# A change to a kernel

A Trainium2 kernel in raw Bass. Each change is traced through the code before it is run; then its result is given, and at the end why.

## The inputs

The reference program's inputs, by name, type and shape:

~~~text
x: float32 [16, 512, 128]
adj: float32 [512, 512]
L0_gnn_Wg0: float32 [128, 128]
L0_gnn_bg0: float32 [128]
L0_gnn_Wg1: float32 [128, 128]
L0_gnn_bg1: float32 [128]
L0_gnn_Wih: float32 [4, 512, 128]
L0_gnn_Whh: float32 [4, 512, 128]
L0_gnn_bih: float32 [4, 512]
L0_gnn_bhh: float32 [4, 512]
L1_gnn_alpha_train: float32 [512]
L1_gnn_w: float32 [128, 128]
L1_gnn_d: float32 [128]
L1_gnn_fc_in_w: float32 [128, 128]
L1_gnn_fc_in_b: float32 [128]
L2_gnn_W1: float32 [128, 128]
L2_gnn_b1: float32 [128]
L2_gnn_W2: float32 [128, 128]
L2_gnn_b2: float32 [128]
L3_gnn_W_lin: float32 [128, 128]
L3_gnn_W_val: float32 [128, 128]
L3_gnn_a: float32 [4, 32]
L3_gnn_W_out: float32 [128, 128]
L3_gnn_src: int32 [256]
L3_gnn_dst: int32 [256]
~~~

## The kernel

This version passes the check below. Parts that the changes do not touch are left out, as marked.

~~~python
from contextlib import ExitStack
import concourse.bass as bass
from concourse import mybir
F32 = mybir.dt.float32
I32 = mybir.dt.int32
ALU = mybir.AluOpType
ACT = mybir.ActivationFunctionType
AX = mybir.AxisListType
ds = bass.ds
P = 128
N = 512
C = N // P
B = 16
D = 128
TINY = 1e-30
HOUSE = N - 2
class Link:
    def __init__(self, eng, sem, lag=0):
        self.eng, self.sem, self.lag, self.n = eng, sem, lag, 0
    def __call__(self, ins):
        self.n += 1
        ins.then_inc(self.sem, 1)
        if self.n > self.lag:
            self.eng.wait_ge(self.sem, self.n - self.lag)
    def start(self, ins):
        self.n += 1
        ins.then_inc(self.sem, 1)
    def wait(self, back=0):
        self.eng.wait_ge(self.sem, self.n - back)
    def flush(self):
        self.eng.wait_ge(self.sem, self.n)
    def now(self, ins):
        self.n += 1
        ins.then_inc(self.sem, 1)
        self.flush()
    def restart(self):
        self.eng.sem_clear(self.sem)
        self.n = 0
def magnitude(dve, out, x):
    return dve.scalar_tensor_tensor(out=out, in0=x, scalar=-1.0, in1=x, op0=ALU.mult, op1=ALU.max)
def take(eng, sem, n=1):
    eng.wait_ge(sem, n)
    eng.sem_inc(sem, -n)
def allocators(nc, ctx):
    def sb(name, shape, dt=F32):
        return ctx.enter_context(nc.sbuf_tensor(name, shape, dt))
    def ps(name, shape, dt=F32):
        return ctx.enter_context(nc.psum_tensor(name, shape, dt))
    def sem(name):
        return ctx.enter_context(nc.semaphore(name))
    return sb, ps, sem
def laplacian(nc, k, adj, x, ins):
    with ExitStack() as ctx:
        sb, ps, sem = allocators(nc, ctx)
# ... lines 55 to 74 left out
            def get(to, name, view):
                sp.dma_start(to, view(ins[name])).then_inc(k.weights_loaded, 16)
# ... lines 77 to 96 left out
        def _(pool):
            link = Link(pool, pool_link)
            link(pool.memset(k.ones[:], 1.0))
            pool.affine_select(out=k.ident[:], in_=k.ones[:], compare_op=ALU.is_equal, fill=0.0, base=0,
                               pattern=[[-1, P]], channel_multiplier=1).then_inc(consts, 1)
            pool.iota(k.iota[:], pattern=[[1, N]], base=0, channel_multiplier=0,
                      allow_small_or_imprecise_dtypes=True).then_inc(consts, 1)
            pool.iota(k.node[:], pattern=[[P, C]], base=0, channel_multiplier=1,
                      allow_small_or_imprecise_dtypes=True).then_inc(consts, 1)
# ... lines 106 to 121 left out
        def _(act):
            act.wait_ge(deg_ready, 1)
            act.activation(sums[:, 5, :], sums[:, 4, :], ACT.Sqrt).then_inc(root_ready, 1)
# ... lines 125 to 165 left out
NB = 32
DELTA = 2.0 ** -50
def tridiagonal(nc, k):
    with ExitStack() as ctx:
        sb, ps, sem = allocators(nc, ctx)
        BF16 = mybir.dt.bfloat16
        PARTS = 3
        A = sb("A", [P, C, N])
# ... lines 174 to 176 left out
        first = sb("first", [P, C, N])
# ... lines 178 to 194 left out
        side = sb("side", [P, C])
# ... lines 196 to 236 left out
        pos = {}
        def window(c, start, steps):
            return vwv[:, c].rearrange("p j t -> p (j t)")[:, 8 + start:8 + start + 4 * steps]
        def norm_of(n):
            return totals[:, 2:4] if n >= 3 else change[:, 0, 0:2]
        @block.vector
        def _(dve):
            did = [0]
            def mark(ins, *name):
                did[0] += 1
                ins.then_inc(dve_did, 1)
                pos[name] = did[0]
            def after(*name):
                dve.wait_ge(dve_did, pos[name])
            def after_all():
                dve.wait_ge(dve_did, did[0])
# ... lines 253 to 277 left out
            def split(p, c0):
                if c0 == C - 1:
                    return
                o = c0 * P
                n_casts = sum(2 * (C - pc0) for pp, _, _, pc0 in panels if pp < p and pc0 < C - 1)
                for i, r in enumerate(range(c0, C)):
                    dve.wait_ge(cast_ready, n_casts + i + 1)
                    mark(dve.tensor_tensor(rest[:, r, o:N], A[:, r, o:N], parts[:, 0, r, o:N], ALU.subtract), "rest", p, r)
                for i, r in enumerate(range(c0, C)):
                    dve.wait_ge(cast_ready, n_casts + (C - c0) + i + 1)
                    mark(dve.tensor_tensor(parts[:, 2, r, o:N], rest[:, r, o:N], parts[:, 1, r, o:N], ALU.subtract),
                         "split", p)
            rows_made = [0]
            def step(j, row, c0, last):
# ... lines 292 to 300 left out
                w = vwv[:, c0:C, 2 + j, 1]
                def scaled(out, first_pair, count, by):
                    return dve.tensor_tensor(out.rearrange("p c (j t) -> p c j t", t=2),
                                             vwv[:, c0:C, 2 + first_pair:2 + first_pair + count, 0:2],
                                             by.rearrange("p (j t) -> p j t", t=2).unsqueeze(1).broadcast_to([P, n, count, 2]),
                                             ALU.mult)
                def pair_terms():
                    dve.wait_ge(coef_ready, row - row // NB)
                    mark(scaled(prod[:, c0:C, 0:2 * j], 0, j, coef[:, 0:2 * j]), "prod")
# ... lines 310 to 409 left out
            for p, base, steps, c0 in panels:
# ... lines 411 to 415 left out
                dve.wait_ge(turned_ready, p + 1)
                dve.wait_ge(half_ready, base + steps)
                dve.tensor_copy(vw_t[0:4 * steps, o:N], change[0:4 * steps, 0, o:N]).then_inc(sides_ready, 1)
                if c0 < C - 1:
                    dve.wait_ge(parts_ready, base + steps)
                after_all()
                dve.sem_clear(dve_did)
# ... lines 423 to 443 left out
        def _(pool):
# ... lines 445 to 450 left out
            for t, value in ((k.refl, 0.0), (k.tau, 0.0), (k.off, 0.0), (tiny, TINY * 1e-6)):
                pool.memset(t[:], value).then_inc(set_up, 1)
            for p, base, steps, c0 in panels:
                n = C - c0
                pool.wait_ge(opened, p + 1)
                link(pool.memset(x_rest[:], 0.0))
                for j in range(steps):
# ... lines 458 to 467 left out
                    pool.wait_ge(dve_did, pos["whole", row])
                    pool.tensor_tensor(side[:, c0:C], side[:, c0:C], whole, ALU.add).then_inc(side_ready, 1)
                    if n > 1:
                        pool.wait_ge(x0_ready, row + 1)
# ... lines 472 to 476 left out
        def _(pe):
            def norm(j, c0):
                n = C - c0
                if n >= 3:
                    pe.matmul(norm_of(n), k.ones[:], xx_sum[:], start=True, stop=True).then_inc(norm_ready, 1)
                    return
                for c in range(c0, C):
                    last = pe.matmul(norm_of(n), vwv[:, c, j % 2, 1:2].broadcast_to([P, P]), vwv[:, c, j % 2, 1:3],
                                     start=(c == c0), stop=(c == C - 1))
                last.then_inc(norm_ready, 1)
            def coefs(row, j):
                pe.wait_ge(newest_ready, row - row // NB)
                pe.wait_ge(dve_did, pos["on_pairs", row])
                used = 2 * j + 2 * min(j, 2)
                pe.matmul(coef[:, 0:used], k.ones[:], on_pairs_sum[:, 0:used], start=True, stop=True).then_inc(coef_ready, 1)
            def row_of(row, count):
                c = (row + 1) // P
                pe.matmul(row_e[:, 0:2 * count].rearrange("p (j t) -> p j t", t=2), first[:, c, row:row + 1].broadcast_to([P, P]),
                          vwv[:, c, 2:2 + count, 1:3], start=True, stop=True).then_inc(row_ready, 1)
            def products(c0, rows):
                for r in rows:
                    for c in range(c0, C):
                        for i in range(PARTS):
                            last = pe.matmul(product[:, r, 0:PARTS], parts[:, i, c, r * P:(r + 1) * P], x_parts[:, c, :],
                                             start=(c == c0 and i == 0), stop=(c == C - 1 and i == PARTS - 1))
                return last
            changed = 0
            pe.wait_ge(opened, 1)
            for p, base, steps, c0 in panels:
# ... lines 506 to 542 left out
                o = c0 * P
                pe.wait_ge(vt_ready, base + steps)
                pe.wait_ge(dve_did, pos["w", base + steps - 1])
                for i in range(2):
                    for c in range(c0, C):
# ... lines 548 to 555 left out
            for c in range(C):
                pe.matmul(change[:, 0, c * P:(c + 1) * P], k.ones[:], first[:, c, 0:P], start=True, stop=True)
            pe.matmul(change[:, 1, 0:P], k.ones[:], first[:, 0, P:2 * P], start=True, stop=True).then_inc(set_up, 1)
        @block.scalar
        def _(act):
            def casts(p, c0, where):
                if c0 == C - 1:
                    return
                o = c0 * P
                for r in range(c0, C):
                    if p:
                        act.wait_ge(dve_did, pos["changed", p, r])
                    act.copy(parts[:, 0, r, o:N], A[:, r, o:N]).then_inc(cast_ready, 1)
                for r in range(c0, C):
                    act.wait_ge(dve_did, pos["rest", p, r])
                    act.copy(parts[:, 1, r, o:N], rest[:, r, o:N]).then_inc(cast_ready, 1)
            act.wait_ge(set_up, 5)
            act.wait_ge(opened, 1)
            for p, base, steps, c0 in panels:
                n = C - c0
                casts(p, c0, None)
                for j in range(steps):
                    row = base + j
                    if j == 0:
# ... lines 580 to 583 left out
                    act.activation(root[:], norm_of(n)[:, 0:1], ACT.Sqrt, bias=tiny[:]).then_inc(root_ready, 1)
                    act.copy(vwv[:, c0:C, 1 - j % 2, 2], first[:, c0:C, row + 1]).then_inc(e_ready, 1)
                    act.wait_ge(dve_did, pos["tau", row])
                    act.activation(vwv[:, c0:C, 2 + j, 0:3:2], v[:, c0:C].unsqueeze(2).broadcast_to([P, n, 2]), ACT.Copy,
                                   scale=tau).then_inc(vt_ready, 1)
                    act.wait_ge(vt_ready, row + 1)
                    act.activation(vt_half[:, c0:C], vwv[:, c0:C, 2 + j, 0], ACT.Copy, scale=0.5).then_inc(half_ready, 1)
                    if j + 1 < steps:
                        act.wait_ge(dve_did, pos["ae_old" if j else "ae", row])
                        act.copy(prod_e[:, c0:C, 0], A[:, c0:C, row + 2]).then_inc(column_ready, 1)
                    if n > 1:
                        act.wait_ge(dve_did, pos["x", row + 1])
                        act.copy(x_parts[:, c0:C, 0], vwv[:, c0:C, 1 - j % 2, 1]).then_inc(x0_ready, 1)
                    if j + 1 < steps:
                        c, new = (row + 2) // P, min(j + 1, 2)
                        act.wait_ge(dve_did, pos["w", row])
                        act.activation(on_pairs_sum[:, 2 * j + 2:2 * j + 2 + 2 * new].rearrange("p (j t) -> p j t", t=2),
                                       vwv[:, c, 3 + j - new:3 + j, 1:3], ACT.Copy, scale=first[:, c, row + 1:row + 2])\
                            .then_inc(newest_ready, 1)
                act.wait_ge(turned_ready, p + 1)
                act.copy(wv_t[0:4 * steps, c0 * P:N], change[0:4 * steps, 1, c0 * P:N]).then_inc(sides_ready, 1)
                act.activation(k.off[:, base:base + steps], off_panel[:, 0:steps], ACT.Copy, scale=-1.0)
                act.copy(k.tau[:, base:base + steps], tau_panel[:, 0:steps])
                act.copy(k.refl[:, c0:C, base:base + steps], vwv[:, c0:C, 2:2 + steps, 0])
                act.wait_ge(opened, p + 2)
                act.drain().then_inc(panel_kept, 1)
ROUNDS = 3
CUTS = 15
BLOCK = 8
SPLITS = (N // 32, N // 16, N // 8, N // 4, N // 2)
WEIGHT_LOADS = 23
class Unit:
    def __init__(self, n, s, nb, nw, first, slot, t, gate0):
        self.n, self.s, self.nb, self.nw, self.first, self.slot, self.t, self.gate0 = n, s, nb, nw, first, slot, t, gate0
        self.size = nb * nw
        self.gates = [g for g in range(4) if t or g != 1]
        self.last = t == s - 1
def recurrent_units():
    units, gate = [], 0
    for s, nb in ((1, 1), (2, 2), (3, 2), (4, 4)):
        for i in range(B // nb // 2):
            for t in range(s):
                for slot in range(2):
                    u = Unit(len(units), s, nb, N // s, (2 * i + slot) * nb, slot, t, gate)
                    gate += len(u.gates)
                    units.append(u)
    return units
def eigenvalues_and_recurrence(nc, k):
    L = C * CUTS
    H = N // 2
    BLOCKS = (1 + ROUNDS) * H // BLOCK
    BF16 = mybir.dt.bfloat16
    EXPONENT, TOP = 0x7F800000, 0x7F000000
    BITS = 6
    with ExitStack() as ctx:
        sb, ps, sem = allocators(nc, ctx)
        rows = sb("rows2", [P, 2, H])
        off2 = sb("off2", [P, 2, H])
        span = sb("span", [P, N])
        bound = sb("bound", [P, 1])
        width = sb("width", [P, 1])
        steps = sb("steps", [P, CUTS])
        size2 = sb("size2", [P, 2, 2, L], I32)
        size = sb("size", [P, 2, L], I32)
        poly = sb("poly", [P, 2, 2, BLOCK + 2, L])
        sign = sb("signs", [P, 2, 2, BLOCK + 1, L], BF16)
        agree = sb("agree", [P, 2, BLOCK * L], BF16)
        identb = sb("identb", [P, P], BF16)
        zero = sb("zero", [P, BLOCK * L], BF16)
        count = sb("count", [P, L])
        need = sb("need", [P, C])
        need_row = sb("need_row", [P, N], BF16)
        half_count = sb("half_count", [P, L])
        one = sb("one_bf16", [P, 1], BF16)
        number = sb("number", [P, L])
        whole = sb("whole", [P, 1])
        passed = sb("passed", [P, BITS, N], BF16)
        meet = sb("meet", [P, 4, L])
        fewer = sb("fewer", [P, C, CUTS])
        moved = sb("moved", [P, C])
        wih_t = k.u[:].rearrange("p s (g d) -> p (s g) d", d=D)
        whh_t = k.u_t[:].rearrange("p s (g d) -> p (s g) d", d=D)
        wih = k.h[:, 0:4, :].rearrange("p s (g d) -> p (s g) d", d=D)
        whh = k.h[:, 4:8, :].rearrange("p s (g d) -> p (s g) d", d=D)
        square = k.h[:, 8, :].rearrange("p (i d) -> p i d", d=D)
        stack = k.h[0:36, 9, 0:P]
        spread, hidden = k.adj[:, 0:2, :], k.adj[:, 2:4, :]
        mixed, part = k.vec[:, 0:2, :], k.vec[:, 2:4, :]
        conv_bias = sb("gc_bias", [P, D])
        rowsum = sb("rowsum", [1, N])
        gate = sb("gate", [P, 2, 4, N])
        cell = sb("cell", [P, 2, N])
        squashed = sb("squashed", [P, 2, N])
        state = sb("state", [P, 2, N])
        total = ps("total", [P, N])
        both = ps("both_signs", [P, 2, N])
        lanes = ps("lanes", [P, N])
        ring = ps("gate_ps", [P, 4, N])
        cut = lanes[:, 0:L].rearrange("p (g j) -> p g j", j=CUTS)
        term = lanes[:, L:3 * L].rearrange("p (w l) -> p w l", w=2)
        all_passed = lanes[:, 3 * L:3 * L + C]
# ... lines 685 to 715 left out
        FUNCS = (ACT.Sigmoid, ACT.Sigmoid, ACT.Tanh, ACT.Sigmoid)
        COST_IH = {1: 0.9, 2: 1.2, 3: 1.2, 4: 1.5}
        shares = []
        def windows(u):
            return k.h[:, u.first:u.first + u.nb, u.t:u.t + u.s * (u.nw - 1) + 1:u.s]
        def written(u):
            before = [v.n for v in units if v.s == u.s - 1 and v.last and v.first < u.first + u.nb and u.first < v.first + v.nb]
            return max(before) + 1
        @block.tensor
        def _(pe):
# ... lines 726 to 752 left out
            def convolution():
                for i in range(B + 3):
# ... lines 755 to 762 left out
                    if 0 <= b < B:
# ... lines 764 to 768 left out
                        pe.matmul(ring[:, 1, :], k.w[:, 0, :], spread[:, b % 2, :], start=True, stop=False)
                        pe.matmul(ring[:, 1, :], k.rows[0:1, 0, :], rowsum[:], start=False, stop=True).then_inc(conv_ready[1], 1)
                        yield 1, 1.8
                    b = i - 2
# ... lines 773 to 810 left out
            def background():
                yield from weights()
                yield from convolution()
                yield from recurrence()
# ... lines 815 to 817 left out
            def rows_of(b, way, s):
                return sign[:, b, way, s:s + BLOCK, :].rearrange("p s l -> p (s l)")
# ... lines 820 to 853 left out
        def _(act):
# ... lines 855 to 900 left out
            def squash(u):
                act.wait_ge(cell_ready, u.n + 1)
                act.activation(squashed[:, u.slot, 0:u.size], cell[:, u.slot, 0:u.size], ACT.Tanh).then_inc(tanh_ready, 1)
            def recurrence():
                act.wait_ge(bias_added, 1)
                for u in units:
                    w = (u.s - 1) * 4
                    for p, g in enumerate(u.gates):
                        act.wait_ge(gates_ready, u.gate0 + p + 1)
                        if p == 0 and u.n >= 2:
                            act.wait_ge(state_ready, u.n - 1)
                        act.activation(gate[:, u.slot, g, 0:u.size], ring[:, (u.gate0 + p) % 4, 0:u.size], FUNCS[g],
                                       bias=k.gate_bias[:, w + g:w + g + 1]).then_inc(gates_read, 1)
                        if p == 0 and u.n:
                            squash(units[u.n - 1])
                        yield 1
                squash(units[-1])
            def background():
                yield from weights()
                yield from convolution()
                yield from recurrence()
            work = background()
            pieces = 0
            for j in range(BLOCKS):
                b = j % 2
                take(act, poly_full)
                take(act, sign_free)
                act.activation(sign[:, b], poly[:, b, :, 1:BLOCK + 2, :], ACT.Sign).then_inc(sign_full, 1)
                act.drain().then_inc(poly_free, 1)
                while j and pieces < shares[j - 1]:
                    pieces += next(work)
                take(act, both_full)
                take(act, agree_free)
                act.activation(agree[:], both[:, :, 0:BLOCK * L], ACT.Abs).then_inc(agree_full, 1)
            for n in work:
                pieces += n
        @block.gpsimd
        def _(pool):
            link = Link(pool, pool_link)
            pool.wait_ge(cols_ready, 1)
            pool.tensor_tensor(k.gate_bias[:], k.cols[:, 0:16], k.cols[:, 16:32], ALU.add).then_inc(bias_added, 1)
            pool.wait_ge(bias_ready, 2)
            for b in range(B):
                pool.wait_ge(conv_done[2], b + 1)
                here = mixed[:, b % 2, :].rearrange("p (c d) -> p c d", d=D)
                pool.tensor_tensor(here, here, conv_bias[:].unsqueeze(1).broadcast_to([P, C, D]), ALU.add).then_inc(mixed_ready, 1)
            def state_of(u):
                pool.wait_ge(tanh_ready, u.n + 1)
                og, th = gate[:, u.slot, 3, 0:u.size], squashed[:, u.slot, 0:u.size]
                if u.last:
                    pool.tensor_tensor(windows(u), og.rearrange("p (b w) -> p b w", w=u.nw),
                                       th.rearrange("p (b w) -> p b w", w=u.nw), ALU.mult).then_inc(state_ready, 1)
                else:
                    pool.tensor_tensor(state[:, u.slot, 0:u.size], og, th, ALU.mult).then_inc(state_ready, 1)
            for u in units:
                if u.n:
                    state_of(units[u.n - 1])
                ig, fg, gg, og = (gate[:, u.slot, g, 0:u.size] for g in range(4))
                c, ab = cell[:, u.slot, 0:u.size], part[:, u.slot, 0:u.size]
                pool.wait_ge(gates_read, u.gate0 + len(u.gates))
                if u.n >= 2:
# ... lines 962 to 970 left out
        def _(dve):
# ... lines 972 to 980 left out
            link(magnitude(dve, span[:], k.diag[:]))
            link(magnitude(dve, k.work[:], k.off[:]))
            link(dve.tensor_tensor(span[:], span[:], k.work[:], ALU.add))
            link(dve.tensor_tensor(span[:, 1:N], span[:, 1:N], k.work[:, 0:N - 1], ALU.add))
            link(dve.tensor_reduce(bound[:], span[:], AX.X, ALU.max))
            link(dve.tensor_scalar(bound[:], bound[:], TINY, None, ALU.add))
            link(dve.tensor_scalar(width[:], bound[:], 2.002 / (P * L + 1), None, ALU.mult))
            link(dve.memset(k.lam[:], 0.0))
            link(dve.tensor_scalar(bound[:], bound[:], -1.0007, None, ALU.mult))
            link(dve.tensor_scalar(k.lam[:], k.lam[:], bound[:], None, ALU.add))
            link(dve.tensor_scalar(need[:], k.node[:], -2.0, float(N), ALU.mult, ALU.add))
            link(dve.tensor_scalar(need_row[:], k.iota[:], -1.0, float(H), ALU.mult, ALU.add))
            link(dve.memset(one[:], 1.0))
            link(dve.tensor_scalar(whole[:], k.node[:, 0:1], float(L), None, ALU.mult))
            link(dve.tensor_scalar(number[:], k.iota[:, 1:L + 1], whole[:], None, ALU.add))
            link(dve.tensor_scalar(flat, number[:], width[:], bound[:], ALU.mult, ALU.add))
            dve.nop().then_inc(total_clear, 1)
            take(dve, poly_free)
            link.restart()
            pair = Link(dve, dve_link, lag=1)
            def sweep():
                link(dve.memset(poly[:, 0, :, 0, :], 0.0))
                link(dve.memset(poly[:, 0, :, 1, :], 1.0))
                link.restart()
                for i in range(H // BLOCK // 4):
                    for turn in range(4):
                        b = turn % 2
                        for s in range(BLOCK):
                            row = i * (4 * BLOCK) + (turn * BLOCK + s)
                            last = s == BLOCK - 1
                            for way in range(2):
                                pair(dve.scalar_tensor_tensor(out=term[:, way, :], in0=flat, scalar=rows[:, way, row:row + 1],
                                                              in1=poly[:, b, way, s + 1, :], op0=ALU.subtract, op1=ALU.mult))
                            if last:
                                pair(dve.tensor_scalar(size2[:], poly[:, b, :, s:s + 2, :].bitcast(I32), EXPONENT, None,
                                                       ALU.bitwise_and))
                            for way in range(2):
                                pair(dve.scalar_tensor_tensor(out=poly[:, b, way, s + 2, :], in0=poly[:, b, way, s, :],
                                                              scalar=off2[:, way, row:row + 1], in1=term[:, way, :],
                                                              op0=ALU.mult, op1=ALU.subtract))
                                if last and way == 0:
                                    pair(dve.tensor_tensor(size[:], size2[:, :, 0, :], size2[:, :, 1, :], ALU.max))
                                elif last:
                                    pair(dve.tensor_scalar(size[:], size[:], -1.0, float(TOP), ALU.mult, ALU.add))
                        pair.flush()
                        dve.nop().then_inc(poly_full, 1)
                        newest = poly[:, b, :, BLOCK:BLOCK + 2, :]
                        take(dve, poly_free)
                        pair.now(dve.tensor_tensor(poly[:, 1 - b, :, 0:2, :], newest,
                                                   size[:].bitcast(F32).unsqueeze(2).broadcast_to([P, 2, 2, L]), ALU.mult))
                    pair.restart()
                p0, p1, r0, r1 = (poly[:, 0, way, s, :] for way in range(2) for s in range(2))
                e = k.off[:, H - 1:H]
                m = [meet[:, j, :] for j in range(4)]
                link(dve.tensor_tensor(m[0], r1, p1, ALU.mult))
                link(dve.scalar_tensor_tensor(out=m[1], in0=r0, scalar=e, in1=p0, op0=ALU.mult, op1=ALU.mult))
                link(dve.tensor_scalar(m[1], m[1], e, None, ALU.mult))
                link(dve.tensor_tensor(m[0], m[0], m[1], ALU.subtract))
                for j, y in ((0, m[0]), (1, r0), (2, p1), (3, r1)):
                    link(dve.tensor_scalar(m[j], y, 0.0, 2.0, ALU.is_ge, ALU.mult))
                    link(dve.tensor_scalar(m[j], m[j], -1.0, None, ALU.add))
                link(dve.tensor_tensor(m[0], m[0], m[2], ALU.mult))
                link(dve.tensor_tensor(m[0], m[0], m[3], ALU.subtract))
                link(dve.tensor_tensor(m[0], m[0], m[1], ALU.mult))
                take(dve, total_ready)
                link(dve.tensor_reduce(count[:], total[:, 0:BLOCK * L].rearrange("p (s l) -> p l s", l=L), AX.X, ALU.add))
                dve.nop().then_inc(total_clear, 1)
                link(dve.scalar_tensor_tensor(out=count[:], in0=count[:], scalar=float(-N), in1=m[0],
                                              op0=ALU.add, op1=ALU.add))
            sweep()
            link(dve.tensor_scalar(half_count[:], count[:], 0.5, None, ALU.mult))
            link.restart()
            for l in range(L):
                if l >= BITS:
                    dve.wait_ge(passed_read, l - BITS + 1)
                dve.tensor_scalar(passed[:, l % BITS, :], need_row[:], half_count[:, l:l + 1], None, ALU.is_le)\
                    .then_inc(passed_ready, 1)
            dve.wait_ge(passed_read, L)
            pair.now(dve.scalar_tensor_tensor(out=k.lam[:], in0=all_passed, scalar=width[:], in1=k.lam[:],
                                              op0=ALU.mult, op1=ALU.add))
            pair.restart()
            with dve.Fori(0, ROUNDS) as _:
                link(dve.tensor_scalar(width[:], width[:], 1.0 / (CUTS + 1), None, ALU.mult))
                link(dve.tensor_scalar(steps[:], k.iota[:, 1:CUTS + 1], width[:], None, ALU.mult))
                link(dve.tensor_tensor(cut, steps[:].unsqueeze(1).broadcast_to([P, C, CUTS]),
                                       k.lam[:].unsqueeze(2).broadcast_to([P, C, CUTS]), ALU.add))
                link.restart()
                sweep()
                link(dve.tensor_tensor(fewer[:], count[:].rearrange("p (g j) -> p g j", g=C),
                                       need[:].unsqueeze(2).broadcast_to([P, C, CUTS]), ALU.is_ge))
                link(dve.tensor_reduce(moved[:], fewer[:], AX.X, ALU.add))
                link(dve.scalar_tensor_tensor(out=k.lam[:], in0=moved[:], scalar=width[:], in1=k.lam[:],
                                              op0=ALU.mult, op1=ALU.add))
                link.restart()
            link(dve.tensor_scalar(width[:], width[:], 0.5, None, ALU.mult))
            link(dve.tensor_scalar(k.lam[:], k.lam[:], width[:], None, ALU.add))
STEPS = 8
def diffusion_terms(nc, k):
    dt = 1.0 / STEPS
    from math import comb
    with ExitStack() as ctx:
        sb, ps, sem = allocators(nc, ctx)
        half = sb("half", [P, N])
        keep = sb("keep", [P, N])
        scaled = sb("scaled_w", [P, D])
        W = sb("W", [P, D])
        power = sb("power", [P, STEPS + 1, D])
        pi = sb("pi", [P, STEPS + 1, D])
        dcol = sb("dcol", [P, 1])
        S, q, M = k.S, k.M, k.M
        bank = ps("diff_ps", [P, 8, N])
# ... lines 1092 to 1097 left out
        def _(dve):
            link = Link(dve, dve_link)
            dve.wait_ge(sig, 1)
            link(dve.tensor_scalar(half[:], half[:], 0.5 * dt, None, ALU.mult))
            link(dve.tensor_tensor(S[:], k.adj_t[:], half[:].unsqueeze(1).broadcast_to([P, C, N]), ALU.mult))
            link(dve.tensor_scalar(keep[:], half[:], -1.0, 1.0 - dt, ALU.mult, ALU.add))
            for c in range(C):
                here = slice(c * P, (c + 1) * P)
                link(dve.tensor_tensor(keep[:, here], keep[:, here], k.ident[:], ALU.mult))
                link(dve.tensor_tensor(S[:, c, here], S[:, c, here], keep[:, here], ALU.add))
            link(dve.tensor_scalar(dcol[:], k.cols[:, 34:35], 0.0, 1.0, ALU.max, ALU.min))
            link(dve.tensor_scalar(scaled[:], k.sq_t[:, 0, :], dcol[:], dt, ALU.mult, ALU.mult))
            link(dve.tensor_copy(power[:, 0, :], k.ident[:]))
            ready.append(link.n)
# ... lines 1112 to 1133 left out
        def _(act):
            act.activation(half[:], k.alpha[:], ACT.Sigmoid).then_inc(sig, 1)
        @block.tensor
        def _(pe):
            pe.wait_ge(dve_link, ready[1])
            pe.matmul(bank[:, 0, 0:D], k.sq_t[:, 0, :], scaled[:], start=True, stop=True).then_inc(pe_done, 1)
            for j in range(2, STEPS + 1):
                pe.wait_ge(dve_link, ready[j])
                pe.matmul(bank[:, j % 2, 0:D], W[:], power[:, j - 1, :], start=True, stop=True).then_inc(pe_done, 1)
            pe.wait_ge(dve_link, ready[STEPS + 2])
            for i in range(STEPS + 1):
                pe.matmul(bank[:, 2 + i // 4, (i % 4) * D:(i % 4 + 1) * D], k.w[:, 4, :], pi[:, i, :], start=True, stop=True)
                last = pe.matmul(bank[0:1, 5 + i // 4, (i % 4) * D:(i % 4 + 1) * D], k.cols[:, 33:34], pi[:, i, :],
                                 start=True, stop=True)
            last.then_inc(pe_done, 1)
def vectors_and_diffusion(nc, k):
    with ExitStack() as ctx:
        sb, ps, sem = allocators(nc, ctx)
        S2, S3 = k.u_t, sb("S3", [P, C, N])
        moved = sb("moved_x", [P, 2, 4, N])
# ... lines 1154 to 1176 left out
        def _(pool):
            pool.wait_ge(top_ready, 1)
            pool.partition_all_reduce(one[:, 1:2], one[:, 0:1], P, bass.bass_isa.ReduceOp.max).then_inc(tops_ready, 1)
        ORDER = [("turn", c) for c in range(C)] + [("once", b) for b in range(4)]
        ORDER += [("square", c) for c in range(C)] + [("twice", b) for b in range(4)]
# ... lines 1182 to 1203 left out
        def held(q, g, c):
            return acc[:, c, :, :] if g == 1 else k.x[:, c, q * 4:q * 4 + 4, :]
        def turned(b, j):
            return moved[:, j - 1, b % 4, :] if j else k.h[:, b, :]
        @block.tensor
        def _(pe):
            for n, step in enumerate(ORDER):
# ... lines 1211 to 1213 left out
                if first > 0:
                    pe.wait_ge(free, first)
                if kind == "turn":
                    for c in range(C):
# ... lines 1218 to 1241 left out
                else:
                    q, g, nt = step
                    def ahead(c):
                        return pe.matmul(here, S3[:, c, nt * P:(nt + 1) * P],
                                         held(q, g + 1, c).rearrange("p b d -> p (b d)"), start=(c == 0),
                                         stop=(c == C - 1 and g == 1))
                    if g < 2:
                        pe.wait_ge(free, max(first, place[q, g + 1, 0] + 1))
                        ahead(0)
                    for b in range(4):
# ... lines 1252 to 1254 left out
                    if g < 2:
                        pe.wait_ge(free, max(place[q, g + 1, C - 1], place["bias", 0]) + 1)
                        for c in range(1, C):
                            last = ahead(c)
# ... lines 1259 to 1286 left out
        def _(dve):
# ... lines 1288 to 1342 left out
            link(dve.tensor_tensor(gam[:], k.vec[:], k.vec[:], ALU.mult))
            dve.tensor_reduce(norm[:], gam[:], AX.X, ALU.add).then_inc(norm_ready, 1)
            dve.tensor_copy(one[:, 0:1], k.lam[:, C - 1:C]).then_inc(top_ready, 1)
            dve.wait_ge(root_ready, 1)
            link(dve.reciprocal(norm[:], root[:]))
# ... lines 1348 to 1351 left out
            def join(m, c):
                link(dve.tensor_scalar(se, k.off[:, m - 1:m], 0.0, 2.0, ALU.is_ge, ALU.mult))
                link(dve.tensor_scalar(se, se, -1.0, None, ALU.add))
                link(dve.tensor_tensor(ae, se, k.off[:, m - 1:m], ALU.mult))
                link(dve.tensor_tensor(a, k.vec[:, :, m - 1], norm[:], ALU.mult))
                link(dve.tensor_tensor(b, k.vec[:, :, m], norm[:], ALU.mult))
                link(dve.tensor_scalar(b, b, se, None, ALU.mult))
                link(dve.tensor_tensor(c, a, b, ALU.add))
                link(dve.tensor_tensor(d, a, b, ALU.subtract))
            def signs(out, x, factor=1.0):
                link(dve.tensor_scalar(out, x, 0.0, 2.0 * factor, ALU.is_ge, ALU.mult))
                link(dve.tensor_scalar(out, out, -factor, None, ALU.add))
# ... lines 1364 to 1397 left out
def back_transform(nc, k):
    LEVELS = 7
    with ExitStack() as ctx:
        sb, ps, sem = allocators(nc, ctx)
# ... lines 1402 to 1407 left out
        scaled = sb("scaled", [P, N])
# ... lines 1409 to 1416 left out
        ALL = [(c, b) for c in range(C) for b in range(B)]
        @block.scalar
        def _(act):
            for first in range(0, C * B, 4):
                norm.sums(act, ALL[first:first + 4])
            norm.act_root(act)
            norm.act_tiles(act, ALL)
        @block.gpsimd
        def _(pool):
            pool.affine_select(out=upper[:], in_=k.ones[:], compare_op=ALU.is_gt, fill=0.0, base=0,
                               pattern=[[1, P]], channel_multiplier=-1).then_inc(consts, 1)
# ... lines 1428 to 1430 left out
            def mine(last):
                turn[0] += 1
                last.then_inc(pe_done, 1)
                pe.wait_ge(dve_done, turn[0])
# ... lines 1435 to 1475 left out
            def theirs():
                turn[0] += 1
                dve.wait_ge(pe_done, turn[0])
            def done():
                dve.drain().then_inc(dve_done, 1)
# ... lines 1481 to 1527 left out
        _, ps, sem = allocators(nc, ctx)
# ... lines 1529 to 1533 left out
        def _(pe):
            for b in range(B):
                if b >= 4:
                    pe.wait_ge(used, b - 3)
                for c in range(C):
                    last = pe.transpose(bank[:, b % 4, c * P:(c + 1) * P], k.h[:, b, c * P:(c + 1) * P], k.ident[:])
                last.then_inc(ready, 1)
        @block.vector
        def _(dve):
            for b in range(B):
                dve.wait_ge(ready, b + 1)
                xb = k.x[:, :, b, :]
                dve.tensor_tensor(xb, xb, bank[:, b % 4, :].rearrange("p (c d) -> p c d", d=D), ALU.add)\
                    .then_inc(used, 1)
def layer_norm(nc, k, tag, out=None):
    R = C * B
    with ExitStack() as ctx:
        sb, _, sem = allocators(nc, ctx)
# ... lines 1552 to 1563 left out
        def _(act):
            for c in range(C):
                act.wait_ge(centred, c + 1)
                act.activation(sq[:, c], k.x[:, c], ACT.Square).then_inc(squared, 1)
            act.wait_ge(var_ready, 1)
            act.activation(root[:], var[:], ACT.Sqrt).then_inc(root_ready, 1)
        @block.vector
        def _(dve):
            link = Link(dve, dve_link)
            per = lambda t, c: t[:, c * B:(c + 1) * B]
            for c in range(C):
                link(dve.tensor_reduce(per(mean, c), k.x[:, c], AX.X, ALU.add))
                link(dve.tensor_scalar(per(mean, c), per(mean, c), 1.0 / D, None, ALU.mult))
                dve.tensor_tensor(k.x[:, c], k.x[:, c], per(mean, c).unsqueeze(2).broadcast_to([P, B, D]),
                                  ALU.subtract).then_inc(centred, 1)
            for c in range(C):
                dve.wait_ge(squared, c + 1)
# ... lines 1581 to 1588 left out
        def _(sp):
            if out is not None:
                for c in range(C):
                    sp.wait_ge(dve_link, 3 * C + 2 + c)
                    sp.dma_start(out[:, c * P:(c + 1) * P, :].rearrange("b p d -> p b d"), k.x[:, c]).then_inc(stored, 16)
                sp.wait_ge(stored, 16 * C)
class Moments:
    def __init__(self, nc, ctx, k, tag):
        sb, _, sem = allocators(nc, ctx)
# ... lines 1598 to 1610 left out
        self.link = sem("norm_link" + tag)
        self.n = 0
    def sums(self, act, tiles):
# ... lines 1614 to 1617 left out
        first = self.n
        if first:
            act.wait_ge(self.squared, first)
        for j, (c, b) in enumerate(tiles):
            i = c * B + b
            act.wait_ge(self.summed, first + j + 1)
            act.activation(self.junk[:, 4 + j, :], self.k.x[:, c, b, :], ACT.Square, bias=self.neg_mean[:, i:i + 1],
                           accum_out=self.squares[:, i:i + 1]).then_inc(self.squared, 1)
        self.n += len(tiles)
    def act_root(self, act):
        act.wait_ge(self.var_ready, 1)
        act.activation(self.root[:], self.squares[:], ACT.Sqrt).then_inc(self.root_ready, 1)
    def dve_scale(self, dve):
        dve.wait_ge(self.squared, C * B)
        dve.tensor_scalar(self.squares[:], self.squares[:], 1.0 / D, 1e-5, ALU.mult, ALU.add).then_inc(self.var_ready, 1)
        dve.wait_ge(self.root_ready, 1)
        dve.reciprocal(self.root[:], self.root[:]).then_inc(self.link, 1)
        dve.wait_ge(self.link, 1)
        dve.tensor_tensor(self.shift[:], self.neg_mean[:], self.root[:], ALU.mult).then_inc(self.scale_ready, 1)
    def act_tiles(self, act, tiles):
        act.wait_ge(self.scale_ready, 1)
        for c, b in tiles:
            i = c * B + b
            to = self.k.x[:, c, b, :]
            act.activation(to, to, ACT.Identity, bias=self.shift[:, i:i + 1], scale=self.root[:, i:i + 1])\
                .then_inc(self.act_done, 1)
    def dve_tiles(self, dve, tiles):
        for c, b in tiles:
            i = c * B + b
            to = self.k.x[:, c, b, :]
            dve.tensor_scalar(to, to, self.neg_mean[:, i:i + 1], self.root[:, i:i + 1], ALU.add, ALU.mult)\
                .then_inc(self.dve_done, 1)
DVE_TILES = [(c, b) for c in range(C) for b in range(10)]
ACT_TILES = [(c, b) for c in range(C) for b in range(10, B)]
def turn_x(nc, k):
    with ExitStack() as ctx:
        _, ps, sem = allocators(nc, ctx)
# ... lines 1655 to 1660 left out
        def _(pe):
            for b in range(B):
                if b >= 4:
                    pe.wait_ge((used_dve, used_act)[b % 2], (b - 4) // 2 + 1)
                for c in range(C):
                    last = pe.transpose(bank[:, b % 4, c * P:(c + 1) * P], k.x[:, c, b, :], k.ident[:])
                last.then_inc(ready, 1)
        @block.vector
        def _(dve):
            for b in range(0, B, 2):
                dve.wait_ge(ready, b + 1)
                dve.tensor_copy(k.h[:, b, :], bank[:, b % 4, :]).then_inc(used_dve, 1)
        @block.scalar
        def _(act):
            for b in range(1, B, 2):
                act.wait_ge(ready, b + 1)
                act.copy(k.h[:, b, :], bank[:, b % 4, :]).then_inc(used_act, 1)
E = 256
HEADS = 4
EC = E // P
DH = D // HEADS
def spectral(nc, k):
    with ExitStack() as ctx:
        sb, ps, sem = allocators(nc, ctx)
# ... lines 1685 to 1751 left out
        def _(pool):
            pool.memset(a_cols[:], 0.0).then_inc(pool_done, 1)
        @block.vector
        def _(dve):
# ... lines 1756 to 1759 left out
            for i in range(B + 2):
# ... lines 1761 to 1766 left out
                if 0 <= b:
                    dve.wait_ge(ready[2], b + 1)
                    dve.tensor_tensor(res[:, :, b, :], bank[2][:, b % 2, :].rearrange("p (c d) -> p c d", d=D),
                                      bias[:].unsqueeze(1).broadcast_to([P, C, D]), ALU.add).then_inc(done[2], 1)
            for j in range(16):
                g, nt = j // C, j % C
# ... lines 1773 to 1828 left out
        sb, ps, sem = allocators(nc, ctx)
# ... lines 1830 to 1833 left out
        pair = sb("pair", [P, 2, 2, E])
# ... lines 1835 to 1854 left out
        def _(sp):
            for c in range(C):
                sp.wait_ge(norm.dve_done, (c + 1) * len(DVE_TILES) // C)
                sp.wait_ge(norm.act_done, (c + 1) * len(ACT_TILES) // C)
                sp.dma_start(out[:, c * P:(c + 1) * P, :].rearrange("b p d -> p b d"), k.x[:, c]).then_inc(stored, 16)
            sp.wait_ge(stored, 16 * C)
# ... lines 1861 to 1863 left out
            def theirs():
                turn[0] += 1
                pe.wait_ge(dve_done, turn[0])
            def mine(last):
                last.then_inc(pe_done, 1)
# ... lines 1869 to 1940 left out
        def _(act):
            act.wait_ge(to_act, 1)
            act.activation(log_row[:], tmp[:, 0, :], ACT.Ln).then_inc(act_done, 1)
            act.wait_ge(to_act, 2)
            act.activation(score[:], top[:], ACT.Exp).then_inc(act_done, 1)
            for b in range(B):
                act.wait_ge(added, b + 1)
                norm.sums(act, [(c, b) for c in range(C)])
            norm.act_root(act)
            norm.act_tiles(act, ACT_TILES)
# ... lines 1951 to 1954 left out
            def theirs():
                turn[0] += 1
                dve.wait_ge(pe_done, turn[0])
            def mine():
                dve.drain().then_inc(dve_done, 1)
# ... lines 1960 to 2031 left out
        sb, _, sem = allocators(nc, ctx)
# ... lines 2033 to 2035 left out
        k.iota = sb("iota", [P, N])
# ... lines 2037 to 2060 left out
            k.work = sb("work", [P, N])
            k.lam = sb("lam", [P, C])
# ... lines 2063 to 2076 left out
        sb, _, _ = allocators(nc, ctx)
# ... lines 2078 to 2087 left out
def kernel(**inputs):
# ... lines 2089 to 2094 left out
    for name in inputs:
        a = _np.ascontiguousarray(inputs[name])
        arrays[name + "_dram"] = a
        ins[name] = nc.dram_tensor(name + "_dram", a.shape, _mybir.dt.from_np(a.dtype), kind="ExternalInput").ap()
    out = nc.dram_tensor("out_dram", (16, 512, 128), _mybir.dt.float32, kind="ExternalOutput").ap()
# ... lines 2100 to 2103 left out
~~~

## The check

Each version is built for the chip and then run in the instruction-level simulator with its race detector on. The run must end, and the outputs must be finite and agree with the reference within bounds. A version can fail by a data race, a semaphore race, a deadlock, NaN or inf, wrong values, a read of memory that it has not written, or a refusal by the build. The simulator fills memory that was never written with NaN and refuses most reads of bytes that still belong to an earlier tile.

## Change 1, to the kernel above

~~~diff
--- before.py
+++ after.py
@@ -607,7 +607,7 @@
                 act.copy(k.refl[:, c0:C, base:base + steps], vwv[:, c0:C, 2:2 + steps, 0])
                 act.wait_ge(opened, p + 2)
                 act.drain().then_inc(panel_kept, 1)
-ROUNDS = 3
+ROUNDS = 2
 CUTS = 15
 BLOCK = 8
 SPLITS = (N // 32, N // 16, N // 8, N // 4, N // 2)
@@ -633,7 +633,7 @@
     H = N // 2
     BLOCKS = (1 + ROUNDS) * H // BLOCK
     BF16 = mybir.dt.bfloat16
-    EXPONENT, TOP = 0x7F800000, 0x7F000000
+    EXPONENT, TOP, ONE = 0x7F800000, 0x7F000000, 0x3F800000
     BITS = 6
     with ExitStack() as ctx:
         sb, ps, sem = allocators(nc, ctx)
@@ -661,6 +661,14 @@
         meet = sb("meet", [P, 4, L])
         fewer = sb("fewer", [P, C, CUTS])
         moved = sb("moved", [P, C])
+        scales = sb("scales", [P, 2, L])
+        value = sb("value", [P, L])
+        chosen = sb("chosen", [P, C, CUTS])
+        picked = sb("picked", [P, C, CUTS])
+        ends = sb("ends", [P, 4, C])
+        factor = sb("factor", [P, 2, C], I32)
+        nearest = sb("nearest", [P, C])
+        share = sb("share", [P, 3, C])
         wih_t = k.u[:].rearrange("p s (g d) -> p (s g) d", d=D)
         whh_t = k.u_t[:].rearrange("p s (g d) -> p (s g) d", d=D)
         wih = k.h[:, 0:4, :].rearrange("p s (g d) -> p (s g) d", d=D)
@@ -932,6 +940,8 @@
                 take(act, both_full)
                 take(act, agree_free)
                 act.activation(agree[:], both[:, :, 0:BLOCK * L], ACT.Abs).then_inc(agree_full, 1)
+                while j % (H // BLOCK) == H // BLOCK - 1 and pieces < shares[j]:
+                    pieces += next(work)
             for n in work:
                 pieces += n
         @block.gpsimd
@@ -998,9 +1008,11 @@
             take(dve, poly_free)
             link.restart()
             pair = Link(dve, dve_link, lag=1)
-            def sweep():
+            def sweep(scaled=False):
                 link(dve.memset(poly[:, 0, :, 0, :], 0.0))
                 link(dve.memset(poly[:, 0, :, 1, :], 1.0))
+                if scaled:
+                    link(dve.memset(scales[:], 0.0))
                 link.restart()
                 for i in range(H // BLOCK // 4):
                     for turn in range(4):
@@ -1026,6 +1038,8 @@
                         dve.nop().then_inc(poly_full, 1)
                         newest = poly[:, b, :, BLOCK:BLOCK + 2, :]
                         take(dve, poly_free)
+                        if scaled:
+                            pair.start(dve.tensor_tensor(scales[:], scales[:], size[:], ALU.add))
                         pair.now(dve.tensor_tensor(poly[:, 1 - b, :, 0:2, :], newest,
                                                    size[:].bitcast(F32).unsqueeze(2).broadcast_to([P, 2, 2, L]), ALU.mult))
                     pair.restart()
@@ -1036,6 +1050,8 @@
                 link(dve.scalar_tensor_tensor(out=m[1], in0=r0, scalar=e, in1=p0, op0=ALU.mult, op1=ALU.mult))
                 link(dve.tensor_scalar(m[1], m[1], e, None, ALU.mult))
                 link(dve.tensor_tensor(m[0], m[0], m[1], ALU.subtract))
+                if scaled:
+                    link(dve.tensor_copy(value[:], m[0]))
                 for j, y in ((0, m[0]), (1, r0), (2, p1), (3, r1)):
                     link(dve.tensor_scalar(m[j], y, 0.0, 2.0, ALU.is_ge, ALU.mult))
                     link(dve.tensor_scalar(m[j], m[j], -1.0, None, ALU.add))
@@ -1059,21 +1075,51 @@
             pair.now(dve.scalar_tensor_tensor(out=k.lam[:], in0=all_passed, scalar=width[:], in1=k.lam[:],
                                               op0=ALU.mult, op1=ALU.add))
             pair.restart()
-            with dve.Fori(0, ROUNDS) as _:
-                link(dve.tensor_scalar(width[:], width[:], 1.0 / (CUTS + 1), None, ALU.mult))
-                link(dve.tensor_scalar(steps[:], k.iota[:, 1:CUTS + 1], width[:], None, ALU.mult))
+            def refine(first, pieces):
+                link(dve.tensor_scalar(width[:], width[:], 1.0 / pieces, None, ALU.mult))
+                link(dve.tensor_scalar(steps[:], k.iota[:, first:first + CUTS], width[:], None, ALU.mult))
                 link(dve.tensor_tensor(cut, steps[:].unsqueeze(1).broadcast_to([P, C, CUTS]),
                                        k.lam[:].unsqueeze(2).broadcast_to([P, C, CUTS]), ALU.add))
                 link.restart()
-                sweep()
+                sweep(scaled=(first == 0))
                 link(dve.tensor_tensor(fewer[:], count[:].rearrange("p (g j) -> p g j", g=C),
                                        need[:].unsqueeze(2).broadcast_to([P, C, CUTS]), ALU.is_ge))
                 link(dve.tensor_reduce(moved[:], fewer[:], AX.X, ALU.add))
+            for _ in range(ROUNDS - 1):
+                refine(1, CUTS + 1)
                 link(dve.scalar_tensor_tensor(out=k.lam[:], in0=moved[:], scalar=width[:], in1=k.lam[:],
                                               op0=ALU.mult, op1=ALU.add))
-                link.restart()
-            link(dve.tensor_scalar(width[:], width[:], 0.5, None, ALU.mult))
-            link(dve.tensor_scalar(k.lam[:], k.lam[:], width[:], None, ALU.add))
+            refine(0, CUTS - 1)
+            whole_scale = fewer[:].rearrange("p g j -> p (g j)")
+            link(dve.tensor_tensor(whole_scale, scales[:, 0, :], scales[:, 1, :], ALU.add))
+            link(dve.tensor_scalar(moved[:], moved[:], 1.0, float(CUTS - 1), ALU.max, ALU.min))
+            link(dve.tensor_tensor(chosen[:], k.iota[:, 1:CUTS + 1].unsqueeze(1).broadcast_to([P, C, CUTS]),
+                                   moved[:].unsqueeze(2).broadcast_to([P, C, CUTS]), ALU.is_equal))
+            at_cuts = value[:].rearrange("p (g j) -> p g j", g=C)
+            for i, of in enumerate((at_cuts, fewer[:])):
+                for side in range(2):
+                    link(dve.tensor_tensor(picked[:, :, 0:CUTS - 1], of[:, :, side:side + CUTS - 1], chosen[:, :, 0:CUTS - 1],
+                                           ALU.mult))
+                    link(dve.tensor_reduce(ends[:, 2 * i + side, :], picked[:, :, 0:CUTS - 1], AX.X, ALU.add))
+            link(dve.tensor_tensor(nearest[:], ends[:, 2, :], ends[:, 3, :], ALU.min))
+            link(dve.tensor_tensor(ends[:, 2:4, :], nearest[:].unsqueeze(1).broadcast_to([P, 2, C]), ends[:, 2:4, :],
+                                   ALU.subtract))
+            link(dve.tensor_scalar(factor[:], ends[:, 2:4, :], float(ONE), 0.0, ALU.add, ALU.max))
+            link(dve.tensor_tensor(ends[:, 0:2, :], ends[:, 0:2, :], factor[:].bitcast(F32), ALU.mult))
+            good, gap, part_way = (share[:, i, :] for i in range(3))
+            link(dve.tensor_scalar(ends[:, 2:4, :], ends[:, 0:2, :], 0.0, None, ALU.is_ge))
+            link(dve.tensor_tensor(good, ends[:, 2, :], ends[:, 3, :], ALU.not_equal))
+            link(dve.tensor_tensor(gap, ends[:, 0, :], ends[:, 1, :], ALU.subtract))
+            link(dve.tensor_tensor(gap, gap, good, ALU.mult))
+            link(dve.tensor_tensor(gap, gap, good, ALU.subtract))
+            link(dve.tensor_scalar(gap, gap, 1.0, None, ALU.add))
+            link(dve.reciprocal(part_way, gap))
+            link(dve.tensor_tensor(part_way, part_way, ends[:, 0, :], ALU.mult))
+            link(dve.tensor_scalar(part_way, part_way, 0.5, None, ALU.subtract))
+            link(dve.tensor_tensor(part_way, part_way, good, ALU.mult))
+            link(dve.scalar_tensor_tensor(out=moved[:], in0=part_way, scalar=-0.5, in1=moved[:], op0=ALU.add, op1=ALU.add))
+            link(dve.scalar_tensor_tensor(out=k.lam[:], in0=moved[:], scalar=width[:], in1=k.lam[:],
+                                          op0=ALU.mult, op1=ALU.add))
 STEPS = 8
 def diffusion_terms(nc, k):
     dt = 1.0 / STEPS
~~~

### Trace

1. The hunks, in order.
- `ROUNDS` goes from 3 to 2, so `BLOCKS = (1 + ROUNDS) * H // BLOCK` goes from 128 to 96.
- New constant `ONE = 0x3F800000`.
- Eight SBUF tensors: `scales`, `value`, `chosen`, `picked`, `ends`, `factor` (I32), `nearest`, `share`.
- ScalarE: a second `while` after the `agree` activation, at j = 31, 63, 95; touches `pieces`, `shares[j]`.
- `sweep(scaled)`: memset of `scales` through `link`.
- `pair.start(scales += size)` before `pair.now`; touches `dve_link`, `scales`, `size`.
- Copy of `m[0]` into `value`.
- `dve.Fori` becomes Python calls `refine(1, 16)` and `refine(0, 14)`; the loop-end `link.restart()` goes; an interpolation tail reads `value`, `scales`, `fewer`, `moved` and writes `k.lam`.

2. Block counts. VectorE runs `sweep()`, then `refine(1, 16)`, then `refine(0, 14)`: three sweeps of `H // BLOCK // 4` = 8 times 4 = 32 blocks, 96 in all. ScalarE loops `range(BLOCKS)` = 3 * 256 // 8 = 96. `poly_full` and `poly_free` balance as before. The TensorE block loop is mostly left out.

3. The counter of `link` against `dve_link`. `pair` is printed on `dve_link`; the line that creates `link` is left out. The printed code pairs `link.restart()` with `pair = Link(dve, dve_link, lag=1)` and uses `pair.now` right after `link.restart()`, which reads as one shared semaphore; the counts below assume it.
- First `sweep()`: `link.restart()` after the memsets, eight `pair.restart()`, semaphore 0, `link.n` = 0. The tail links count 4 + 8 + 3 + 2 = 17, `half_count` makes 18, then restart. `pair.now` waits for 1, and `pair.restart()` clears.
- `refine(1, 16)`: three links, restart, two memsets, restart, loop, 17 tail links, `fewer` 18, `moved` 19, the `k.lam` update 20.
- Does the removed `link.restart()` leave the counter out of step? Under `Fori` the waits were constants reused per trip, so the restart was needed. Unrolled, `refine(0, 14)` goes on with 21, 22, 23; the semaphore reads the same values, and each link waits for its own increment. `link.restart()` follows the wait for 23. In step.
- Last sweep: three memsets, restart, then 18 tail links with the `value` copy, and the tail runs on with full waits.

4. `pair.start` on `scales`. Pair calls per turn: 8 * 4 + 3 = 35, and `pair.flush()` waits for 35. With `scaled`, `start` makes n = 36 with no wait, and `now` makes 37 and waits for 37.
- Read of `size`: its last writer is `tensor_scalar(size[:], size[:], -1.0, float(TOP), ...)`, call 35, covered by the flush.
- Next write of `size`: in the next turn, after `now` has seen 37, which needs both increments.
- `scales` read-modify-write: each trip is separated from the last by that flush. The first trip follows the linked memset.
- The neighbour `poly` multiply only reads `size` and writes other bytes.
- `pair.restart()` clears after the wait for 4 * 37 = 148, with no increment in flight.
The Trainium skill, "VectorE: DVE Perf Modes", warns that a same-engine read after write needs a semaphore; each such pair here has one.

5. Operand types. `tensor_tensor(scales, scales, size)` mixes fp32 and I32 inputs in SBUF, both from partition 0, both [P, 2, 60]. The same page gives the engine as fp32 inside with integer operands converted, exact only below 2^24. `size` holds TOP minus an exponent field: a multiple of 2^23 with 8 significant bits, so conversion is exact. The sum of 32 terms has at most 13 significant bits, and the sum of both ways 14: exact. `factor` is I32 written from an fp32 value between 0 and ONE, a multiple of 2^23, below 2^31. A builder check on mixed dtypes is not stated in the Trainium skill; it stays a small open risk.

6. First reads. `scales`: memset in the scaled sweep. `value`: written in that sweep from `m[0]` before `m[0]` is overwritten by signs. `chosen`: written whole. `picked[:, :, 0:14]`: written and read on the same slice; column 14 is never read. `ends` rows 0 to 3 are written by (i, side) = (0,0), (0,1), (1,0), (1,1). `gap` and `part_way` are written first from `ends` and `gap`. `fewer` is overwritten as `whole_scale` only after `moved` was reduced from it through `link`. `k.iota[:, 0:15]` is in range. No unwritten read.

7. The arithmetic of the last round. The bracket has width W; `width` = W/14 and cuts j = 0..14 run from `lam` to `lam + W`. `moved` counts cuts below the eigenvalue, clamped to 1..14, so the root lies between cut `moved - 1` and cut `moved`. `chosen[j]` is 1 where j + 1 = `moved`, j in 0..13. Side 0 picks cut `moved - 1`, side 1 picks cut `moved`. The indices agree.
- Scale: each rescale multiplies by 2^(127 - E), with integer image ONE + (127 - E) * 2^23. The true value is the stored value divided by the product of the factors. `nearest - S` = -d * 2^23 with d >= 0, and adding ONE gives the bits of 2^-d. The end scaled up more is scaled down. The ONE offsets are 64 on both ends and cancel. `m[0]` is bilinear in the two ways, so the exponents add. Right sign.
- Position: with `good` = 1, `gap` = v0 - v1 and t = v0 / (v0 - v1) lies in [0, 1]. `moved` becomes (t - 0.5) - 0.5 + moved = moved - 1 + t. With `good` = 0, `gap` = 0 - 0 + 1 = 1 and the result is moved - 0.5, the midpoint.

8. Can the reciprocal give inf? With `good` = 1, one end is >= 0 and the other strictly negative, so `gap` is nonzero after the subtraction. The next two lines compute (gap - 1) + 1 in fp32, and that rounds to 0 when |gap| is below about 3e-8. So the size of `value` matters. After the last rescale the larger of each pair `p0, p1` and `r0, r1` lies in [1, 2). `m[0]` = r1 * p1 - e² * r0 * p0. The end with d = 0 keeps its size. Across a cell of about 2 * bound / 7681 / 16 / 14, roughly 1e-6 * bound, the determinant changes by slope times cell. For an eigenvector small at the middle row, one half polynomial nearly vanishes; p0 and p1 then change sharply between cuts and the normalised gap is large. For a spread eigenvector the slope is about the inverse of squared components, some hundreds, giving a gap near 1e-4 or more. Rounding noise alone is near 1e-7. A zero among 512 lanes is possible but unlikely. A tiny `e` with small r1 * p1 is the weak case, and the inputs are not given.

9. Accuracy. The old result was a cell of W0/4096 at its midpoint. The new one is W0/224 with linear interpolation. Its error is quadratic in the cell over the eigenvalue spacing: cell 1e-6 * bound, spacing about 4e-3 * bound, which is below fp32 noise. Close pairs inside one cell fall back to the midpoint, with an error near 5e-7 * bound. The use of `k.lam` in `vectors_and_diffusion` is partly left out.

10. ScalarE's extra `while`. At j = 31, 63 and 95 it goes up to `shares[j]`, which for j = 31 and 63 the first `while` would otherwise come to at j + 1, after `sign` and the drain; for j = 95 there is no j + 1. Could it wait on TensorE work not yet issued? `shares[j]` appears to count pieces TensorE has traced by block j; the lines that fill it are left out. ScalarE has already incremented `agree_full` for block j and `poly_free`, so TensorE's wait for `agree_full` and VectorE's for `poly_free` in block j need nothing further from ScalarE. `shares[95]` is a new index, and it exists if TensorE appends once per block. The printed lines show no cycle.

11. Space. New bytes per partition: 480 + 240 + 240 + 240 + 64 + 32 + 16 + 48 = 1360. The total cannot be formed; growth is small.

12. Weighing. No race, miscount or unwritten read was found. The riskiest new access is the unwaited `pair.start` on `scales` and `size`, closed by `pair.flush()` before it and the flush in `pair.now` after it. The open risks, in order of being met: a build refusal on mixed dtypes or space, a wait at `shares[j]`, a zero `gap` giving inf, and lost accuracy for close eigenvalues. None is certain, so the forecast is a pass.

Verdict before the run: it passes the check (chance of passing: 66 in 100).

### Result

The version produced NaN or inf.

~~~text
NonfiniteError: share has 16 nonfinite elements, 3.125%
~~~

## Trying a fix

Step 8 found it: `share` is nonfinite in 16 of one [P, C] slice's 512 elements (3.125%). There `(gap - good) + 1.0` most likely rounds a small nonzero `gap` to 0 before `reciprocal`. The repair must add 1 only where `good` is 0.

~~~diff
--- before.py
+++ after.py
@@ -1112,6 +1112,6 @@
             link(dve.tensor_tensor(gap, ends[:, 0, :], ends[:, 1, :], ALU.subtract))
             link(dve.tensor_tensor(gap, gap, good, ALU.mult))
-            link(dve.tensor_tensor(gap, gap, good, ALU.subtract))
-            link(dve.tensor_scalar(gap, gap, 1.0, None, ALU.add))
+            link(dve.tensor_tensor(nearest[:], ends[:, 2, :], ends[:, 3, :], ALU.is_equal))
+            link(dve.tensor_tensor(gap, gap, nearest[:], ALU.add))
             link(dve.reciprocal(part_way, gap))
             link(dve.tensor_tensor(part_way, part_way, ends[:, 0, :], ALU.mult))
~~~

With `good` = 1 the mask in `nearest` is 0 and `gap` keeps its small value; with `good` = 0 it is 0 + 1. The reciprocal then stays finite unless `gap` is nearly subnormal. `nearest` is free after the `ends[:, 2:4, :]` subtraction, both lines wait through `link`, and neither the link count nor space changes. What remains is a second fault so far hidden: lost accuracy where the determinant is rounding noise, though interpolation stays inside the cell. Chance of passing: 85 in 100.

The patched version passed the check.

The run confirms that the patched divisor lines remove the nonfinite values and that the outputs stay within bounds; it was not run on a chip. It does not show the sizes of `gap`; the message of the first run counts 16 nonfinite lanes. The patch cures the fault: small gaps keep their value, and the two links it replaces become two others, so no order is added. It gives up no part of the change, and no printed line repeats the slip.

## Why change 1 failed

The deciding rule is fp32 rounding: beside −1 the spacing is 2^-24 inward and 2^-23 outward, so a positive `gap` up to 2^-25, or a negative one up to 2^-24 in size, is lost. The Trainium skill, "VectorE: DVE Perf Modes", gives the engine as fp32 inside, so a chip would likely lose it too. Before the change these lines added half of `width` and divided by nothing.

The trace in hindsight. Step 8 found the two lines and then dismissed them: "A zero among 512 lanes is possible but unlikely." That rested on a guessed slope, "a gap near 1e-4 or more", with no inputs at hand. Its own noise figure, "near 1e-7", was only about 1.7 to 3.4 times the threshold, depending on the sign of `gap`, and nothing printed puts a floor under `gap`.

One fact in that step was false. "The larger of each pair ... lies in [1, 2)" does not follow: `size2` is read from `poly[:, b, :, s:s + 2, :]` at s = 7, rows 7 and 8, while `newest` is rows 8 and 9, so that read puts no lower bound under the rescaled pair. The threshold, "below about 3e-8", was short: for a negative `gap` the loss reaches 6e-8.

Step 12 listed this third, in order of being met. The patched version keeps the mixed dtypes, the new tensors and the `shares[j]` loop, and it passed, so in this check those risks were empty.

To carry over. Where a divisor is guarded by subtracting a mask and adding 1, compare the smallest value it can take in the unguarded lanes with the fp32 spacing at 1. If no line bounds it from below, as with a difference of values taken on either side of a root, a zero in some lane cannot be ruled out.
